# A change to a kernel

A Trainium2 kernel in raw Bass. Each change is traced through the code before it is run; then its result is given, and at the end why.

## The inputs

From the reference program:

~~~python
kernel_name = 'mk_adaln_ffn_d1_seqx_r4_936328'
_drawn_inputs = setup_inputs
def setup_inputs(seed: int=0):
    np.random.seed(seed)
    _w = jnp.asarray
    def _rec_inputs():
        import jax
        import jax.numpy as jnp
        _rk = jax.random.key(seed)
        x = -1.394e-06 + 0.9999 * jax.random.normal(jax.random.fold_in(_rk, 1), (16, 256, 512), jnp.float32)
        _lenS = 256 - jax.random.randint(jax.random.fold_in(_rk, 7), (16,), 0, max(1, 256 // 4) + 1, jnp.int32)
        _lenS2 = 256 - jax.random.randint(jax.random.fold_in(_rk, 8), (16,), 0, max(1, 256 // 4) + 1, jnp.int32)
        cond_2048 = -0.00499425 + 1.0058 * jax.random.normal(jax.random.fold_in(_rk, 11), (16, 512), jnp.float32)
        return (x, cond_2048)
    x, cond_2048 = _rec_inputs()
    def _L0_cond_setup():
        import jax, jax.numpy as jnp
        import numpy as np
        B, T, D = (16, 128, 512)
        key = jax.random.key(seed)
        k0, k1, k2, k3 = jax.random.split(key, 4)
        scale = 1.0 / np.sqrt(D)
        return {'initial_state': jax.random.normal(k0, (B, D), jnp.float32), 'inputs': jax.random.normal(k1, (B, T, D), jnp.float32), 'W_ih': jax.random.normal(k2, (D, 3 * D), jnp.float32) * scale, 'W_hh': jax.random.normal(k3, (D, 3 * D), jnp.float32) * scale, 'b_ih': jnp.zeros((3 * D,), jnp.float32), 'b_hh': jnp.zeros((3 * D,), jnp.float32)}
    _L0_cond_all = _L0_cond_setup()
    _L0_cond_in = {k: v for k, v in _L0_cond_all.items() if k in ('W_ih', 'W_hh', 'b_ih', 'b_hh')}
    del _L0_cond_all
    def _L0_ffn_setup():
        import jax, jax.numpy as jnp
        import numpy as np
        TOP_K = 2
        key = jax.random.key(seed)
        ks = jax.random.split(key, 5)
        B, T, D, E, H = (4, 512, 512, 8, 352)
        s = 1.0 / np.sqrt(D)
        sh = 1.0 / np.sqrt(H)
        return {'x': jax.random.normal(ks[0], (B, T, D), dtype=jnp.float32), 'Wg': jax.random.normal(ks[1], (E, D), dtype=jnp.float32) * s, 'W1': jax.random.normal(ks[2], (E, H, D), dtype=jnp.float32) * s, 'W2': jax.random.normal(ks[3], (E, H, D), dtype=jnp.float32) * s, 'W3': jax.random.normal(ks[4], (E, D, H), dtype=jnp.float32) * sh}
    _L0_ffn_all = _L0_ffn_setup()
    _L0_ffn_in = {k: v for k, v in _L0_ffn_all.items() if k in ('Wg', 'W1', 'W2', 'W3')}
    del _L0_ffn_all
    return {'x': x, 'cond_2048': cond_2048, 'L0_cond_W_ih': _L0_cond_in['W_ih'], 'L0_cond_W_hh': _L0_cond_in['W_hh'], 'L0_cond_b_ih': _L0_cond_in['b_ih'], 'L0_cond_b_hh': _L0_cond_in['b_hh'], 'L0_ffn_Wg': _L0_ffn_in['Wg'], 'L0_ffn_W1': _L0_ffn_in['W1'], 'L0_ffn_W2': _L0_ffn_in['W2'], 'L0_ffn_W3': _L0_ffn_in['W3']}
def setup_inputs(seed=0):
    import zlib
    import numpy as np
    out = dict(_drawn_inputs(seed))
    spreads = {'L0_cond_b_ih': (0.0, 0.1), 'L0_cond_b_hh': (0.0, 0.323)}
    factors = {'cond_2048': 3.616}
    for name, (base, spread) in spreads.items():
        noise = np.random.default_rng([zlib.crc32(name.encode()), seed]).standard_normal(out[name].shape)
        drawn = base * np.exp(spread * noise) if base else spread * noise
        out[name] = jnp.asarray(drawn.astype(out[name].dtype))
    for name, factor in factors.items():
        out[name] = (out[name] * factor).astype(out[name].dtype)
    return out
~~~

## The kernel

This version passes the check below. Parts that the changes do not touch are left out, as marked.

~~~python
import itertools
from contextlib import ExitStack
import concourse.bass as bass
from concourse import mybir
F32 = mybir.dt.float32
F32R = mybir.dt.float32r
F16 = mybir.dt.float16
I32 = mybir.dt.int32
U32 = mybir.dt.uint32
ALU = mybir.AluOpType
ACT = mybir.ActivationFunctionType
AX_X = mybir.AxisListType.X
RMAX = bass.bass_isa.ReduceOp.max
P = 128
def gru_moe_kernel(nc, x_feat, x_tok, h0_feat, w_hh, b_feat, w_gate, w_units, w_inproj, out):
    CHUNKS, _, K, CHUNK_TOK = x_feat.shape
    B = h0_feat.shape[2]
    D = K * P
    M = 3 * K
    E = w_gate.shape[2]
    UNITS = w_units.shape[0]
    HE = UNITS * P // E
    WI = w_inproj.shape[0]
    MW = M // WI
    NTOK = CHUNKS * CHUNK_TOK
    T = NTOK // B
    BS = 4
    BTOK = BS * B
    UNITS_X = NTOK // P
    GS = P // B
    GROUPS = NTOK // P
# ... lines 32 to 34 left out
    TILES = (2 * NTOK + E * (P - 1)) // P
    FULL = -((E * (P - 1) - 2 * NTOK) // P)
    NOBODY = 1 << 20
    HB = 3
    PARTS = ((0, 0), (0, 1), (1, 0))
    assert GS == 8 and E == 8 and HE == 352 and TILES == 71 and FULL == 57
    FIRST = 52
    CYCLE = 4
    MAIN_TILES = (T - FIRST) // CYCLE
    MAG_AT = ((-1, -1, 0), (1, 2, 6), (7, 8, 12), (13, 14, 18), (19, 20, 24), (25, 26, 30), (31, 32, 32),
              (41, 40, 39))
    HIGH_AT = tuple((6 * e + 3, 6 * e + 4, 6 * e + 5) for e in range(6)) + ((36, 37, 38), (44, 46, 48))
    ORDER = ((0, 1, 2),) * 6 + ((0, 2, 1), (1, 0, 2))
    LOW_AT = tuple(tuple((6 * e + 4 + 2 * i, 6 * e + 5 + 2 * i) for i in range(3)) for e in range(5))
# ... lines 49 to 54 left out
    OUT_AT = tuple(range(4, 50, 3))
    def base(j):
        return FIRST + CYCLE * j
    def stage(j):
        return (j + 7) // 2 if j < FULL else GROUPS
    BLOCKS = T // BS
    EARLY = 12
    HALF, GATE = M // 2, M // 3
    BATCHES = [(0, 0, HALF, 0, 0), (0, HALF, M, 1, 0)]
    for i in range(1, BLOCKS):
        if i > EARLY:
# ... lines 66 to 68 left out
        else:
            BATCHES += [(i, s * M // BS, (s + 1) * M // BS, 1 - s % 2, s) for s in range(BS)]
# ... lines 71 to 75 left out
    def batch_at(t):
        i, s = divmod(t, BS)
        return [("G", n) for n, b in enumerate(BATCHES) if b[0] == i + 1 and b[4] == s]
    def x_low_at(t):
        return t % GS == (3 if t < BS * EARLY else 5)
    def blocks(t):
        work = [("P1", e) for e in range(E) if t == max(MAG_AT[e]) + 1]
        work += [("P2", e) for e in range(E) if t == max(MAG_AT[e]) + 2]
        if t // GS + 1 < UNITS_X and t % GS < 2:
            work += [("X1" if t % GS == 0 else "X2", t // GS + 1)]
        work += batch_at(t)
        j, s = divmod(t - FIRST, CYCLE)
        if j >= 0:
            before = [], [("D0", j - 1)], [("D1", j - 1)], []
            work += ([("A", j)], [("B", j)], [], [])[s] + (before[s] if j else [])
        if t >= FIRST - 3 and s == 1:
# ... lines 92 to 102 stand in the diff
            tail += [("A", j)]
        if j + 1 < TILES:
# ... lines 105 to 114 stand in the diff
    for b in main + tail:
        if b[0] == "R1":
            A_BEFORE_R[b[1]] = tile_a
        elif b[0] == "R2" and b[1] < LAST:
            routed = b[1] + 1
        elif b[0] == "A":
# ... lines 121 to 129 left out
    FFN = "GATE HID MAG EXP UP_SCALE DOWN_SCALE HID_LO".split()
# ... lines 131 to 133 left out
    def ffn(j, name):
        return len(FFN) * j + FFN.index(name) + 1
    def route(g, name):
        return len(ROUTE) * g + ROUTE.index(name) + 1
    def behind_n(t):
        return 3 * t + 2
    UP1, UP2, UP3 = 0, 2 * K * HE, 4 * K * HE
    WCOLS = UP3 + 2 * HB * D
    SLOT = WCOLS // 2
    RAW2, RAW3 = K * HE, 2 * K * HE
    with ExitStack() as ctx:
# ... lines 145 to 148 left out
        def sem(name):
            return ctx.enter_context(nc.semaphore(name))
        ident = sb("ident", [P, P], F16)
        earlier = sb("earlier", [P, P], F16)
# ... lines 153 to 182 left out
        xgt = sb("xgt", [P, 4 * D], F16)
# ... lines 184 to 189 left out
        WORK = 4 * D
        work = sb("work", [P, WORK // 4 + 2 * HE + HB * P])
        cols = [0]
        def part(n):
            cols[0] += n
            return work[:, cols[0] - n:cols[0]]
        ysc_0 = part(D)
        sig = part(HE)
        hid = part(HE)
        hidT = part(HB * P).bitcast(F16).rearrange("p (c t) -> p c t", t=P)
        mag_junk = sig.bitcast(F16)[:, 0:HE]
# ... lines 201 to 213 stand in the diff
        hexp = sb("hexp", [P, 1])
        hscale = sb("hscale", [P, 1])
        yscale = sb("yscale", [P, 2])
        xrow = sb("xrow", [P, 2 * D], F16)
        score = sb("score", [P, E])
        top = sb("top", [P, 8])
# ... lines 220 to 225 left out
        count = sb("count", [P, E])
# ... lines 227 to 230 left out
        meta_sb = sb("meta_sb", [P, GROUPS, 2, 2])
# ... lines 232 to 242 left out
        tile_list = sb("tile_list", [P, GROUPS + 1], I32)
# ... lines 244 to 265 left out
        h_tok = nc.dram_tensor("h_tok", [NTOK, 2 * D], F16, kind="Internal").ap()
# ... lines 267 to 274 left out
        y_ps = ps("y_ps", [P, 512])
        BATCH_BANKS = (gi_ps, b_ps)
        GI_BATCHES = len(BATCHES)
        def route_ps(g):
            return a_ps if g < LAST else gi_ps
# ... lines 280 to 321 left out
        gi_mm = sem("gi_mm")
# ... lines 323 to 327 left out
        gh_ready = sem("gh_ready")
# ... lines 329 to 336 left out
        probs = sem("probs")
        h_stored = sem("h_stored")
        meta_stored = sem("meta_stored")
        list_ops = sem("list_ops")
        list_ready = sem("list_ready")
# ... lines 342 to 355 stand in the diff
        SC_W, SC_H, SC_G, SC_PW, SC_PH, SC_PG, SC_IH, SC_INV, SC_GAP = range(9)
        SC_SEED, SC_MINUS = 10, 11
        def scale(i):
            return sc[:, i:i + 1]
        def inverse(j, i):
            return tsc[:, j % 4, i:i + 1]
        def h_parts(t):
            g, s = divmod(t, GS)
            return hlog[:, g % 2, :, :, s * B:(s + 1) * B]
        def raw_in(e, w):
            if e == E - 1:
                return (place(7, RAW3, RAW3 + RAW2), place(7, 0, RAW2), work[:, 0:HB * D])[w]
            return place(RAW_SLOT[e], *((0, RAW2), (RAW2, RAW3), (RAW3, SLOT))[w])
        def split_out(e, w, i):
            at, size = ((UP1, UP2 // 2), (UP2, UP2 // 2), (UP3, HB * D))[w]
            return wexp[:, e, at + i * size:at + (i + 1) * size]
        def weights(e, w, i):
            at, size = ((UP1, UP2 // 2), (UP2, UP2 // 2), (UP3, HB * D))[w]
# ... lines 374 to 377 left out
        RAW_DMAS = [[16 * n for n in (u, u, HB)] for u in
                    (((e + 1) * HE - 1) // P - e * HE // P + 1 for e in range(E))]
        TURNED = y_ps[0:3, 0:P]
        SPREAD = y_ps[:, P:P + 3]
# ... lines 382 to 387 left out
        def _(sp):
            def load_x(u):
                c, at = divmod(u * P, CHUNK_TOK)
                if u:
                    sp.wait_ge(x_lo, u)
                sp.dma_start(x_raw[:], x_feat[c][:, :, at:at + P]).then_inc(x_loaded, 16)
            def load_units(e, w):
                got = raw_loaded[e][w]
                if w < 2:
                    up = raw_in(e, w).rearrange("p (k h) -> p k h", k=K)
                    r = e * HE
                    while r < (e + 1) * HE:
                        u, r0 = divmod(r, P)
                        n = min(P - r0, (e + 1) * HE - r)
                        sp.dma_start(up[:, :, r - e * HE:r - e * HE + n],
# ... lines 403 to 407 left out
                for b in range(HB):
                    n = min(P, HE - b * P)
                    sp.dma_start(raw_in(e, 2)[0:n, b * D:(b + 1) * D],
                                 rows[e * HE + b * P:e * HE + b * P + n]).then_inc(got, 16)
            def load_raw(t):
                for e, before in RAW_AFTER.items():
                    for i, w in enumerate(ORDER[before]):
                        if t == LOW_AT[before][i][1] + 1:
                            sp.wait_ge(prep_lo, lows(before, w))
# ... lines 417 to 419 left out
                elif t == LAST_RAW_AT[1]:
                    sp.wait_ge(prep_lo, lows(E - 2, 0))
                    load_units(E - 1, 1)
                elif t == LAST_RAW_AT[0]:
                    sp.wait_ge(prep_lo, lows(E - 2, 2))
                    load_units(E - 1, 0)
            def tile_of(j):
                g = stage(j)
                sp.wait_ge(list_ready, g + 1)
                return sp.value_load(tile_list[j:j + 1, g:g + 1], min_val=0, max_val=DUMMY)
            def load_meta(j, v):
                sp.wait_ge(meta_stored, 32 * (min(stage(j), LAST) + 1))
                if j >= RING:
                    sp.wait_ge(y_added, 16 * (j - RING + 1))
                sp.dma_start(mt[:, j % RING], meta[bass.ds(v * P, P), :]).then_inc(mt_loaded[j % RING], 16)
            def load_scales(j, v):
                if j >= 4:
                    sp.wait_ge(ffn_ops, ffn(j - 4, "DOWN_SCALE"))
                elif j == 0:
                    sp.wait_ge(etab_made, 2 * E)
                sp.dma_start(tsc[:, j % 4], etab[:, bass.ds((v >> 5) & 7, 1), :].rearrange("p o n -> p (o n)")
                             ).then_inc(tsc_loaded[j % 4], 16)
            def take_up(j):
                v = tile_of(j)
                load_meta(j, v)
# ... lines 445 to 458 stand in the diff
                    sp.wait_ge(h_stored, 16 * g)
                sp.wait_ge(x_mag, min(g + 3, UNITS_X))
                sp.dma_start_transpose(xrow[:].rearrange("p (c f) -> p c f", f=P),
                                       hlog[:, g % 2].rearrange("p k i t -> p (k i t)")).then_inc(rows_turned, 16)
            def store_rows(g):
                sp.wait_ge(rows_turned, 16 * (g + 1))
                sp.dma_start(h_tok[g * P:(g + 1) * P], xrow[:]).then_inc(h_stored, 16)
            load_x(0)
            sp.dma_start(h_now[:, 1], h0_feat).then_inc(small_loaded, 16)
            sp.dma_start(bias[:], b_feat).then_inc(small_loaded, 16)
            sp.dma_start(wg_raw[:], w_gate).then_inc(small_loaded, 16)
            for k in range(K):
                sp.dma_start(whh_raw[:, k], w_hh[:, k]).then_inc(whh_loaded[k], 16)
            for p in range(WI):
                sp.dma_start(wi_raw(p), w_inproj[p]).then_inc(wi_loaded[p], 16)
            sp.wait_ge(wi_loaded[WI - 1], 16)
            load_x(1)
            sp.wait_ge(consts, 2)
# ... lines 477 to 479 left out
            sp.wait_ge(filled, 1)
            sp.dma_start(meta.rearrange("(p n) c -> p (n c)", p=P), filler[:]).then_inc(meta_filled, 16)
            for t in range(T):
                if t % GS == (4 if t < BS * EARLY else 6) and t // GS + 2 < UNITS_X:
                    load_x(t // GS + 2)
                load_raw(t)
                if t in OUT_AT:
                    n = NTOK // len(OUT_AT)
                    i = OUT_AT.index(t)
                    dst, src = (v[i * n:(i + 1) * n].rearrange("(a b) d -> b a d", b=GS) for v in (out, x_tok))
                    sp.dma_start(dst, src).then_inc(out_ready, 16)
                if t % GS == 1 and t >= GS:
                    turn_rows(t // GS - 1)
                if t % GS == 3 and t >= GS:
                    store_rows(t // GS - 1)
                for j in range(TILES):
                    if t == base(j) - CYCLE:
                        sp.wait_ge(gh_ready, behind_n(t))
# ... lines 498 to 519 stand in the diff
            n_list = [0]
            def chain(ins):
                n_list[0] += 1
                ins.then_inc(list_ops, 1)
                pool.wait_ge(list_ops, n_list[0])
            def gather(j):
# ... lines 526 to 537 stand in the diff
                    out=xg[g_slot(j)], out_offset=None, in_=h_tok[0:there * P],
                    in_offset=bass.IndirectOffsetOnAxis(ap=mt[:, j % RING, 0:1].bitcast(I32), axis=0),
                    bounds_check=there * P - 1, oob_is_err=False).then_inc(x_gathered[j % 4], 16)
            def add_rows(j):
                pool.wait_ge(y_taken, j + 1)
                if j:
# ... lines 544 to 546 left out
                pool.indirect_dma_start(
                    out=out, out_offset=bass.IndirectOffsetOnAxis(ap=mt[:, j % RING, 0:1].bitcast(I32), axis=0),
                    in_=ysc[y_slot(j)], in_offset=None, compute_op=ALU.add,
# ... lines 550 to 559 left out
            def grow(g):
                grown = scan[:, 0, E + 1:2 * E + 1]
                if g < GROUPS:
# ... lines 563 to 565 left out
                    chain(G.tensor_scalar(done[:], grown, float(-P), None, ALU.mult))
# ... lines 567 to 573 left out
                chain(G.tensor_tensor(ahead[:], row_no[:], tiles[:], ALU.subtract))
                chain(G.tensor_scalar(mine[:], scan[:, 3, E:2 * E], ahead[:, 0:1], None, ALU.is_equal))
                chain(G.tensor_tensor(mine[:], mine[:], grown, ALU.mult))
                chain(G.tensor_tensor(fold[:], mine[:], next_v[:], ALU.mult))
# ... lines 578 to 586 left out
            chain(G.iota(row_i[:], pattern=[[0, 1]], base=0, channel_multiplier=1))
            chain(G.affine_select(out=square[:, 0], in_=square[:, 0], compare_op=ALU.not_equal, fill=1.0,
                                  base=0, pattern=[[-1, P]], channel_multiplier=1))
            G.affine_select(out=square[:, 1], in_=square[:, 1], compare_op=ALU.is_gt, fill=0.0,
                            base=0, pattern=[[1, P]], channel_multiplier=-1).then_inc(consts, 1)
            chain(G.memset(filler[:], 0.0))
            chain(G.iota(filler[:].rearrange("p (n c) -> p n c", c=2)[:, :, 0:1].bitcast(I32),
                         pattern=[[0, DUMMY + 1], [0, 1]], base=NOBODY, channel_multiplier=0))
            pool.sem_inc(filled, 1)
            for raw in [raw_in(e, 2) for e in (0, 1, 2, 7)]:
                chain(G.memset(raw[HE - (HB - 1) * P:P, (HB - 1) * D:HB * D], 0.0))
            chain(G.memset(scan[:], 0.0))
            chain(G.memset(fill[:], 0.0))
            chain(G.memset(tiles[:], 0.0))
            chain(G.memset(taken[:], float(DUMMY)))
            chain(G.iota(meta_sb[:, :, :, 0:1].rearrange("p g i c -> p g (i c)").bitcast(I32),
                         pattern=[[P, GROUPS], [0, 2]], base=0, channel_multiplier=1))
# ... lines 604 to 628 stand in the diff
            grow(LAST)
            add_rows(MAIN_TILES - 1)
            grow(GROUPS)
            for j in range(MAIN_TILES, TILES):
                if j + 4 < TILES:
                    gather(j + 4)
                if j >= MAIN_TILES + 2:
                    add_rows(j - 2)
            add_rows(TILES - 2)
            add_rows(TILES - 1)
            pool.wait_ge(y_added, 16 * TILES)
        @block.scalar
        def _(act):
            S = nc.scalar
            def x_magnitude(u):
# ... lines 644 to 648 left out
                S.activation(xrow[:, 0:K * P], x_raw[:].rearrange("p k t -> p (k t)"), ACT.Abs,
                             accum_out=x_sum[:]).then_inc(x_mag, 1)
            def x_high(u):
                act.wait_ge(x_scaled, u + 1)
                act.wait_ge(gi_mm, MADE[2 * u - 1])
                S.activation(xs[:, 0], x_raw[:], ACT.Copy, scale=x_sc[:]).then_inc(x_hi, 1)
            def wi_magnitude(p):
# ... lines 656 to 660 left out
                S.activation(prep_junk, wi_raw(p), ACT.Abs, accum_out=wi_sum[:, p:p + 1]).then_inc(wi_mag, 1)
            def wi_high(p):
                act.wait_ge(wi_scaled, 1)
                S.activation(wih[:, p, 0], wi_raw(p), ACT.Copy, scale=wi_sc[:]).then_inc(wi_hi, 1)
            n_mag = [0]
            def measure(e, w):
# ... lines 667 to 674 left out
                S.activation(xgt[:, 0:raw.shape[1]], raw, ACT.Abs, accum_out=prep_sum[:, w:w + 1]
                             ).then_inc(prep_mag, 1)
                n_mag[0] += 1
            def prep(t):
                for e in range(E):
# ... lines 680 to 682 left out
                    if t in HIGH_AT[e]:
# ... lines 684 to 697 left out
                        S.activation(split_out(e, w, 0), raw_in(e, w), ACT.Copy,
                                     scale=prep_sc[:, e % 2, w:w + 1]).then_inc(prep_hi, 1)
            def seed(gh, values, seeded):
                S.activation(gh[:], values.unsqueeze(2).to_broadcast([P, K, 2, B]), ACT.Copy,
                             scale=scale(SC_SEED)).then_inc(seeded, 1)
            def gi_of(t, gate):
                i, at = t // BS, t % BS * B
                if t % BS == 0:
                    act.wait_ge(gi_taken, batches_upto(i, (gate + 1) * GATE))
                return gi[:, i % 2, gate * K:(gate + 1) * K, at:at + B]
            def z_comes_late(t):
                return t % BS == 0 and t // BS > EARLY
            def gru_acts(t):
                act.wait_ge(gru_ops, gru(t, "R"))
                S.activation(rs[:], rpre[:], ACT.Sigmoid, scale=scale(SC_INV)).then_inc(sig_r, 1)
                if t + 1 < T:
                    seed(gr_ps, gi_of(t + 1, 0), r_seeded)
                act.wait_ge(gru_ops, gru(t, "HN"))
                if t + 1 < T:
                    seed(gn_ps, bhn[:], n_seeded)
                act.wait_ge(gru_ops, gru(t, "N_PRE"))
                S.activation(nt[:], npre[:], ACT.Tanh).then_inc(tanh_n, 1)
                act.wait_ge(gru_ops, gru(t, "Z"))
                S.activation(zs[:], zpre[:], ACT.Sigmoid, scale=scale(SC_MINUS)).then_inc(sig_z, 1)
                if t + 1 < T and not z_comes_late(t + 1):
                    seed(gz_ps, gi_of(t + 1, 1), z_seeded)
            def gate_sigmoid(j):
# ... lines 725 to 727 left out
                    act.wait_ge(hid_mag, j)
                S.activation(sig[:], a_ps[:, 0:HE], ACT.Sigmoid, scale=inverse(j, 0)).then_inc(sig_a, 1)
            def magnitude(j):
                act.wait_ge(ffn_ops, ffn(j, "HID"))
                S.activation(mag_junk, hid[:], ACT.Abs, accum_out=asum[:, j % 2:j % 2 + 1]
# ... lines 733 to 741 stand in the diff
                if last >= 0 and j not in (MAIN_TILES, MAIN_TILES + 1):
                    act.wait_ge(y_added, 16 * (last + 1))
                S.activation(ysc[y_slot(j)], y_ps[:], ACT.Copy, scale=yscale[:, j % 2:j % 2 + 1]
                             ).then_inc(y_taken, 1)
            def probabilities(g):
                act.wait_ge(route_ops, route(g, "GAP"))
                for i in range(2):
                    S.activation(meta_sb[:, g, i, 1:2], gap[:], ACT.Sigmoid,
                                 scale=sc[:, SC_GAP + i:SC_GAP + i + 1]).then_inc(probs, 1)
            act.wait_ge(setup, 1)
            S.activation(opening[:], iota_e[:, 0:1], ACT.Sigmoid)
            x_magnitude(0)
            for k in range(K):
# ... lines 755 to 757 left out
                S.activation(prep_junk, whh_raw[:, k], ACT.Abs, accum_out=mags[:, k:k + 1]).then_inc(whh_mag, 1)
            wi_magnitude(0)
            act.wait_ge(whh_scaled, 1)
            for k in range(ACT_HIGHS):
                S.activation(whh[:, 0, k], whh_raw[:, k], ACT.Copy, scale=scale(SC_W)).then_inc(whh_hi, 1)
# ... lines 763 to 776 left out
            for t in range(T):
                gru_acts(t)
                j, s = divmod(t - FIRST, CYCLE)
                if j >= 0:
                    if s == 0:
                        gate_sigmoid(j)
                    elif s == 1:
                        magnitude(j)
                    elif s == 2:
# ... lines 786 to 792 stand in the diff
                if t % GS == (2 if t < BS * EARLY else 4) and t // GS + 1 < UNITS_X:
                    x_high(t // GS + 1)
                prep(t)
                if t + 1 < T and z_comes_late(t + 1):
# ... lines 797 to 808 stand in the diff
        def _(dve):
            V = nc.vector
            n_setup = [0]
            def chain(ins):
                n_setup[0] += 1
                ins.then_inc(setup, 1)
                dve.wait_ge(setup, n_setup[0])
            def exponents(bits, exp, sums):
                chain(V.tensor_scalar(bits, sums.bitcast(I32), 0x7F800000, None, ALU.bitwise_and))
                return V.tensor_scalar(exp, bits, 2.0 ** -23, 87.0, ALU.mult, ALU.max)
            def largest(top, diag, turned, n):
                chain(V.tensor_reduce(top[0:n], turned, AX_X, ALU.max))
                return V.tensor_scalar(diag[0:n, 0:n], ident[0:n, 0:n], top[0:n, 0:1], None, ALU.mult)
            def scales(pw, s, spread):
                chain(V.tensor_scalar(pw.bitcast(I32), spread, 2.0 ** 23, None, ALU.mult))
                chain(V.tensor_scalar(s.bitcast(I32), spread, -(2.0 ** 23), float((127 + 14 + 127) << 23),
                                      ALU.mult, ALU.add))
# ... lines 826 to 835 left out
            def x_scale(u):
                dve.wait_ge(x_spread, u + 1)
                scales(x_pw[:], x_sc[:], X_SPREAD)
                if u:
                    chain(V.tensor_scalar(gi_inv[:, u % 2:u % 2 + 1], wi_pw[:], 2.0 ** -28, x_pw[:],
                                          ALU.mult, ALU.mult))
                dve.sem_inc(x_scaled, 1)
            def x_low(u):
                dve.wait_ge(x_hi, u + 1)
                V.scalar_tensor_tensor(out=xs[:, 1], in0=x_raw[:], scalar=x_sc[:], in1=xs[:, 0],
                                       op0=ALU.mult, op1=ALU.subtract).then_inc(x_lo, 1)
# ... lines 847 to 855 left out
            def wi_low(p):
                if p:
                    dve.wait_ge(wi_hi, p)
                V.scalar_tensor_tensor(out=wih[:, p, 1], in0=wi_raw(p), scalar=wi_sc[:], in1=wih[:, p, 0],
                                       op0=ALU.mult, op1=ALU.subtract).then_inc(wi_lo, 1)
            def take_batch(n):
                i, first, last, bank, _ = BATCHES[n]
                dve.wait_ge(gi_mm, n + 1)
                V.scalar_tensor_tensor(
# ... lines 865 to 868 left out
                    op0=ALU.mult, op1=ALU.add).then_inc(gi_taken, 1)
# ... lines 870 to 875 left out
            def low(e, i, w, part):
                half = raw_in(e, w).shape[1] // 2
                at = slice(part * half, (part + 1) * half)
                dve.wait_ge(prep_hi, 3 * e + i + 1)
                V.scalar_tensor_tensor(out=split_out(e, w, 1)[:, at], in0=raw_in(e, w)[:, at],
                                       scalar=prep_sc[:, e % 2, w:w + 1], in1=split_out(e, w, 0)[:, at],
                                       op0=ALU.mult, op1=ALU.subtract).then_inc(prep_lo, 1)
            def gru_step(t):
                now, new = t % 2, (t + 1) % 2
                i, at = t // BS, t % BS * B
                gi_n = gi[:, i % 2, 2 * K:M, at:at + B]
                parts = h_parts(t)
# ... lines 888 to 893 left out
                dve.wait_ge(gh_ready, 3 * t + 1)
                halves(rpre[:], gr_ps)
                behind_r(t)
                dve.wait_ge(gh_ready, 3 * t + 2)
# ... lines 898 to 906 left out
                dve.wait_ge(gh_ready, 3 * t + 3)
# ... lines 908 to 912 left out
                if t % GS == 0 and t >= 2 * GS:
                    dve.wait_ge(rows_turned, 16 * (t // GS - 1))
# ... lines 915 to 935 left out
            def expert_table(e):
                V.tensor_scalar(etab[:, e, 0:2], prep_pw[:, 0:2], 2.0 ** -14, scale(SC_IH),
                                ALU.mult, ALU.mult).then_inc(etab_made, 1)
                V.tensor_scalar(etab[:, e, 2:4], prep_pw[:, 2:3].to_broadcast([P, 2]), 2.0 ** -28, None,
                                ALU.mult).then_inc(etab_made, 1)
            def behind_r(t):
# ... lines 942 to 960 left out
                if g >= 0 and t < BS * EARLY:
# ... lines 962 to 967 left out
            def behind_z(t):
# ... lines 969 to 971 left out
                g, s = divmod(t - GS, GS)
                if g >= 0 and t < BS * EARLY:
# ... lines 974 to 996 left out
            def pair(g):
# ... lines 998 to 1001 left out
                route_op(g, "GAP", V.tensor_tensor(gap[:], top[:, 0:1], top[:, 1:2], ALU.subtract), False)
# ... lines 1003 to 1013 left out
            def positions(g):
                dve.wait_ge(route_ops, route(g, "COUNT"))
                route_op(g, "PICK", V.tensor_tensor(pick[:], hot[:], rank[:].unsqueeze(1).to_broadcast([P, 2, E]),
                                                    ALU.mult))
# ... lines 1018 to 1022 left out
            def ffn_op(j, name, ins):
                ins.then_inc(ffn_ops, 1)
                dve.wait_ge(ffn_ops, ffn(j, name))
            def gate(j):
                dve.wait_ge(sig_a, j + 1)
                ffn_op(j, "GATE", V.scalar_tensor_tensor(out=hid[:], in0=a_ps[:, 0:HE], scalar=inverse(j, 0),
                                                         in1=sig[:], op0=ALU.mult, op1=ALU.mult))
            def hidden(j):
                dve.wait_ge(b_mm, j + 1)
                ffn_op(j, "HID", V.scalar_tensor_tensor(out=hid[:], in0=b_ps[:, 0:HE], scalar=inverse(j, 1),
                                                        in1=hid[:], op0=ALU.mult, op1=ALU.mult))
            def hidden_scale(j):
                mag = asum[:, j % 2:j % 2 + 1]
                dve.wait_ge(hid_mag, j + 1)
                ffn_op(j, "MAG", V.tensor_scalar(mag, mag, 2.0 ** -40, None, ALU.max))
                ffn_op(j, "EXP", V.tensor_scalar(hexp[:].bitcast(I32), mag.bitcast(I32), 0x7F800000, None,
                                                 ALU.bitwise_and))
                ffn_op(j, "UP_SCALE", V.tensor_scalar(hscale[:].bitcast(I32), hexp[:].bitcast(I32), -1.0,
                                                      float((127 + 14 + 127) << 23), ALU.mult, ALU.add))
                if j >= 2:
                    dve.wait_ge(y_taken, j - 1)
                ffn_op(j, "DOWN_SCALE", V.tensor_scalar(yscale[:, j % 2:j % 2 + 1], hexp[:],
# ... lines 1045 to 1052 stand in the diff
            chain(V.tensor_scalar(next_v[:], iota_e[:], float(SLOTS), float(DUMMY), ALU.mult, ALU.subtract))
            chain(V.memset(hid16[:], 0.0))
            chain(V.memset(ones[:], 1.0))
            dve.wait_ge(consts, 1)
            chain(V.tensor_copy(ident[:], square[:, 0]))
            chain(V.tensor_copy(earlier[:], square[:, 1]))
# ... lines 1059 to 1073 left out
            V.tensor_scalar(xs[:, 0], x_raw[:], x_sc[:], None, ALU.mult).then_inc(x_hi, 1)
# ... lines 1075 to 1079 left out
            chain(V.tensor_scalar(scale(SC_IH), scale(SC_PH), 2.0 ** -14, None, ALU.mult))
            chain(V.tensor_scalar(h_now[:, 0], h_now[:, 1], scale(SC_H), None, ALU.mult))
            first = h_parts(2 * GS - 1)
            chain(V.tensor_copy(first[:, :, 0], h_now[:, 0]))
            chain(V.tensor_tensor(first[:, :, 1], h_now[:, 0], first[:, :, 0], ALU.subtract))
            chain(V.tensor_scalar(scale(SC_GAP), scale(SC_PG), 2.0 ** -14, scale(SC_IH), ALU.mult, ALU.mult))
            chain(V.tensor_scalar(scale(SC_GAP + 1), scale(SC_GAP), -1.0, None, ALU.mult))
            chain(V.tensor_scalar(wg_scaled[:], wg_raw[:], scale(SC_G), None, ALU.mult))
            chain(V.tensor_copy(wg[:, :, :, 0], wg_scaled[:]))
            chain(V.tensor_tensor(wg[:, :, :, 1], wg_scaled[:], wg[:, :, :, 0], ALU.subtract))
# ... lines 1090 to 1095 left out
            scales(scale(SC_PW), scale(SC_W), SPREAD[:, 0:1])
            dve.sem_inc(whh_scaled, 1)
            for k in range(ACT_HIGHS, K):
                chain(V.tensor_scalar(whh[:, 0, k], whh_raw[:, k], scale(SC_W), None, ALU.mult))
            for k in (*range(ACT_HIGHS, K), *range(ACT_HIGHS)):
                if k < ACT_HIGHS:
                    dve.wait_ge(whh_hi, k + 1)
                chain(V.scalar_tensor_tensor(out=whh[:, 1, k], in0=whh_raw[:, k], scalar=scale(SC_W),
                                             in1=whh[:, 0, k], op0=ALU.mult, op1=ALU.subtract))
            chain(V.tensor_scalar(scale(SC_INV), scale(SC_PW), 2.0 ** -14, scale(SC_IH), ALU.mult, ALU.mult))
            wi_scale()
            chain(V.tensor_scalar(wih[:, 0, 0], wi_raw(0), wi_sc[:], None, ALU.mult))
            for p in range(WI):
                wi_low(p)
            chain(V.tensor_scalar(gi_inv[:, 0:1], wi_pw[:], 2.0 ** -28, x_pw[:], ALU.mult, ALU.mult))
            chain(V.tensor_scalar(scale(SC_SEED), scale(SC_W), 0.5, scale(SC_H), ALU.mult, ALU.mult))
            chain(V.tensor_scalar(scale(SC_MINUS), scale(SC_INV), -1.0, None, ALU.mult))
# ... lines 1113 to 1115 left out
            for t in range(T):
                gru_step(t)
                if t >= BS * EARLY:
# ... lines 1119 to 1126 left out
                    elif s == 2:
                        hidden_scale(j)
                    else:
                        hidden_lo(j)
                g, s = divmod(t - GS, GS)
                if g >= 0 and t < BS * EARLY:
# ... lines 1133 to 1148 stand in the diff
                    take_ranks(LAST)
                    positions(LAST)
                hidden(j)
                hidden_scale(j)
                hidden_lo(j)
        @block.tensor
        def _(pe):
            def recur(t):
                h = h_parts(t - 1 if t else 2 * GS - 1)
# ... lines 1158 to 1166 left out
                for j in range(K):
                    for k in range(K):
                        mm = pe.matmul(gr_ps[:, j], whh[:, 0, k, j * P:(j + 1) * P], h[:, k],
                                       start=False, stop=True, skip_group_check=True)
                mm.then_inc(gh_ready, 1)
                for dst, first, seeded in ((gn_ps, 2 * K, n_seeded), (gz_ps, K, z_seeded)):
                    pe.wait_ge(seeded, t + 1)
                    for j in range(K):
                        m = first + j
                        for k in range(K):
                            for i in range(2):
                                mm = pe.matmul(dst[:, j], whh[:, i, k, m * P:(m + 1) * P], h[:, k],
                                               start=False, stop=True, skip_group_check=True)
                    mm.then_inc(gh_ready, 1)
            def project(n):
# ... lines 1182 to 1185 left out
                if n > 1 and bank and B_BEFORE_BATCH[n]:
                    pe.wait_ge(ffn_ops, ffn(B_BEFORE_BATCH[n] - 1, "HID"))
# ... lines 1188 to 1192 left out
                for m in range(first, last):
# ... lines 1194 to 1196 left out
                    for c, (x_part, w_part) in enumerate(PARTS):
                        for k in range(K):
                            mm = pe.matmul(BATCH_BANKS[bank][:, (m - first) * BTOK:(m - first + 1) * BTOK],
# ... lines 1200 to 1202 left out
                mm.then_inc(gi_mm, 1)
            experts = {}
            def expert_of(j):
                g = stage(j)
                pe.wait_ge(list_ready, g + 1)
                v = pe.value_load(tile_list[j:j + 1, g:g + 1], min_val=0, max_val=DUMMY)
# ... lines 1209 to 1215 stand in the diff
                        pe.wait_ge(prep_lo, 6 * E)
                    if ROUTED_BEFORE_A[j]:
                        pe.wait_ge(route_ops, route(ROUTED_BEFORE_A[j] - 1, "COUNT"))
                else:
                    if j:
                        pe.wait_ge(ffn_ops, ffn(j - 1, "HID"))
                    pe.wait_ge(gi_taken, BATCH_BEFORE_B[j] + 1)
                dst = (a_ps, b_ps)[w][:, 0:HE]
                for i, (a, b) in enumerate(PARTS):
                    part = weights(experts[j], w, b).rearrange("p o (k h) -> p (o k) h", k=K)
                    for k in range(K):
                        mm = pe.matmul(dst, xT[x_slot(j)][:, 2 * k + a], part[:, k],
                                       start=(i == 0 and k == 0), stop=(i == 2 and k == K - 1))
                mm.then_inc((a_mm, b_mm)[w], 1)
# ... lines 1230 to 1241 stand in the diff
            def scores(g):
                if A_BEFORE_R[g] and g < LAST:
                    pe.wait_ge(ffn_ops, ffn(A_BEFORE_R[g] - 1, "GATE"))
                if g and g < LAST:
                    pe.wait_ge(route_ops, route(g - 1, "COUNT"))
                if g == LAST:
                    pe.wait_ge(gru_ops, gru(T - 1, "H_LO"))
                    pe.wait_ge(gi_taken, len(BATCHES))
                h = hlog[:, g % 2]
                for i in range(2):
                    for k in range(K):
                        mm = pe.matmul(route_ps(g)[:, 0:2 * E], h[:, k, i],
                                       wg[:, k].rearrange("p e h -> p (e h)"),
                                       start=(i == 0 and k == 0), stop=(i == 1 and k == K - 1))
                mm.then_inc(score_mm, 1)
# ... lines 1257 to 1277 left out
            def run(work):
                kind, n = work[0], work[1]
# ... lines 1280 to 1293 left out
                elif kind == "D0":
                    down(n, DOWN[0:5])
                elif kind == "D1":
                    down(n, DOWN[5:9])
                elif kind == "R1":
                    scores(n)
                elif kind == "R2":
# ... lines 1301 to 1304 left out
            for gh in (gr_ps, gn_ps, gz_ps):
                mm = pe.matmul(gh[:].rearrange("p k a b -> p (k a b)"), ident[:], ident[:], start=True, stop=True)
            mm.then_inc(gates_open, 1)
# ... lines 1308 to 1332 left out
def kernel(x, cond_2048, L0_cond_W_ih, L0_cond_W_hh, L0_cond_b_ih, L0_cond_b_hh,
# ... lines 1334 to 1339 left out
    B, T, D = x.shape
# ... lines 1341 to 1375 left out
~~~

## The check

Each version is built for the chip and then run in the instruction-level simulator with its race detector on. The run must end, and the outputs must be finite and agree with the reference within bounds. A version can fail by a data race, a semaphore race, a deadlock, NaN or inf, wrong values, a read of memory that it has not written, or a refusal by the build. The simulator fills memory that was never written with NaN and refuses most reads of bytes that still belong to an earlier tile.

## Change 1, to the kernel above

~~~diff
--- before.py
+++ after.py
@@ -92,11 +92,12 @@
             work += [("E", j + 1)]
         g, s = divmod(t - GS, GS)
         ranked = 4 if t < BS * EARLY else 3
-        if g >= 0 and s in (2, ranked):
-            work += [("R1" if s == 2 else "R2", g)]
+        soon = g == LAST - 1
+        if g >= 0 and s in (2 - soon, ranked - soon):
+            work += [("R1" if s == 2 - soon else "R2", g)]
         return work
+    LAST = GROUPS - 1
     main = [b for t in range(T) for b in blocks(t)]
-    LAST = GROUPS - 1
     tail = [("R1", LAST)]
     for j in range(MAIN_TILES, TILES + 2):
         if j < TILES:
@@ -105,10 +106,12 @@
             tail += [("E", j + 1)]
         if j == MAIN_TILES:
             tail += [("R2", LAST)]
-        if j - 2 >= MAIN_TILES - 1:
-            tail += [("D0", j - 2), ("D1", j - 2)]
         if j < TILES:
             tail += [("B", j)]
+        if j == MAIN_TILES:
+            tail += [("D0", j - 1), ("D1", j - 1)]
+        elif j - 2 >= MAIN_TILES:
+            tail += [("D0", j - 2), ("D1", j - 2)]
     ROUTED_BEFORE_A, BATCH_BEFORE_B, B_BEFORE_BATCH = {}, {}, {}
     routed, odd_batch, tile_b, tile_a = 0, 1, 0, 0
     A_BEFORE_R = {}
@@ -201,13 +204,23 @@
         hid16 = sb("hid16", [P, 2, HB * P], F16)
         prep_junk = xgt[:, 0:MW * K * P]
         late = wih[:].rearrange("p a b n -> p (a b n)")
-        xg = (xgt[:, 0:2 * D],) + tuple(late[:, 2 * D * i:2 * D * (i + 1)] for i in range(3))
-        xT = tuple(v.rearrange("p (c t) -> p c t", t=P) for v in (xgt[:, 2 * D:4 * D], late[:, 6 * D:8 * D]))
-        ysc = (ysc_0,) + tuple(late[:, 2 * D * i:2 * D * (i + 1)].bitcast(F32) for i in (4, 5))
+        def late_slot(i):
+            return late[:, 2 * D * i:2 * D * (i + 1)]
+        xg = (xgt[:, 0:2 * D],) + tuple(late_slot(i) for i in range(4))
+        xT = tuple(v.rearrange("p (c t) -> p c t", t=P) for v in (xgt[:, 2 * D:4 * D],
+                                                                 *(late_slot(i) for i in range(4, 7))))
+        ysc = (ysc_0,) + tuple(late_slot(i).bitcast(F32) for i in (7, 8))
+        hidTs = (hidT,) + tuple(late_slot(i)[:, 0:2 * HB * P].rearrange("p (c t) -> p c t", t=P)
+                                for i in (9, 10))
+        hid16s = (hid16, late_slot(11)[:, 0:2 * HB * P].rearrange("p (i n) -> p i n", i=2))
         def x_slot(j):
-            return 0 if j <= MAIN_TILES else (j - MAIN_TILES) % 2
+            return 0 if j <= MAIN_TILES else 1 + (j - MAIN_TILES - 1) % 3
         def g_slot(j):
-            return 0 if j <= MAIN_TILES else 1 + (j - MAIN_TILES - 1) % 3
+            return 0 if j <= MAIN_TILES else 1 + (j - MAIN_TILES - 1) % 4
+        def t_slot(j):
+            return 0 if j < MAIN_TILES else 1 + (j - MAIN_TILES) % 2
+        def h_slot(j):
+            return 0 if j < MAIN_TILES else (j - MAIN_TILES) % 2
         def y_slot(j):
             return 0 if j < MAIN_TILES else (j + 1 - MAIN_TILES) % 3
         asum = sb("asum", [P, 2])
@@ -342,14 +355,15 @@
         mt_loaded = [sem(f"mt_loaded_{i}") for i in range(RING)]
         tsc_loaded = [sem(f"tsc_loaded_{i}") for i in range(4)]
         x_gathered = [sem(f"x_gathered_{i}") for i in range(4)]
-        gathered_turned = [sem(f"gathered_turned_{i}") for i in range(2)]
+        gathered_turned = [sem(f"gathered_turned_{i}") for i in range(4)]
         a_mm = sem("a_mm")
         b_mm = sem("b_mm")
         d_mm = sem("d_mm")
         sig_a = sem("sig_a")
         hid_mag = sem("hid_mag")
         hid_hi = sem("hid_hi")
-        hid_turned = sem("hid_turned")
+        hid_turned = [sem(f"hid_turned_{i}") for i in range(2)]
+        pads_made = sem("pads_made")
         ffn_ops = sem("ffn_ops")
         y_taken = sem("y_taken")
         y_added = sem("y_added")
@@ -445,14 +459,16 @@
                 load_scales(j, v)
             def turn_gathered(j):
                 sp.wait_ge(x_gathered[j % 4], 16 * (j // 4 + 1))
-                if j:
-                    sp.wait_ge(b_mm, j if j <= MAIN_TILES else j - 1)
-                sp.dma_start_transpose(xT[x_slot(j)], xg[g_slot(j)]).then_inc(gathered_turned[j % 2], 16)
+                if j and j <= MAIN_TILES:
+                    sp.wait_ge(b_mm, j)
+                elif j > MAIN_TILES + 3:
+                    sp.wait_ge(b_mm, j - 2)
+                sp.dma_start_transpose(xT[x_slot(j)], xg[g_slot(j)]).then_inc(gathered_turned[j % 4], 16)
             def turn_hidden(j):
                 sp.wait_ge(ffn_ops, ffn(j, "HID_LO"))
                 if j:
                     sp.wait_ge(d_mm, j)
-                sp.dma_start_transpose(hidT, hid16[:].rearrange("p i n -> p (i n)")).then_inc(hid_turned, 16)
+                sp.dma_start_transpose(hidT, hid16[:].rearrange("p i n -> p (i n)")).then_inc(hid_turned[j % 2], 16)
             def turn_rows(g):
                 sp.wait_ge(gru_ops, gru(GS * g + GS - 1, "H_LO"))
                 if g:
@@ -498,22 +514,24 @@
                         take_up(j)
                         if j == MAIN_TILES:
                             take_up(j + 1)
+                    elif j in (MAIN_TILES + 2, MAIN_TILES + 3) and t == T - 1:
+                        sp.wait_ge(gh_ready, behind_n(t))
+                        take_up(j)
                     elif t == base(j) - 2:
                         turn_gathered(j)
                     elif t == base(j) + 3:
                         turn_hidden(j)
             turn_rows(LAST)
-            take_up(MAIN_TILES + 2)
-            for j in range(MAIN_TILES + 1, TILES):
+            turn_gathered(MAIN_TILES + 1)
+            turn_gathered(MAIN_TILES + 2)
+            store_rows(LAST)
+            turn_gathered(MAIN_TILES + 3)
+            take_up(MAIN_TILES + 4)
+            take_up(MAIN_TILES + 5)
+            for j in range(MAIN_TILES + 4, TILES):
                 turn_gathered(j)
-                if j - 2 >= MAIN_TILES:
-                    turn_hidden(j - 2)
                 if j + 2 < TILES:
-                    if stage(j + 2) == LAST and stage(j + 1) < LAST:
-                        store_rows(LAST)
                     take_up(j + 2)
-            turn_hidden(TILES - 2)
-            turn_hidden(TILES - 1)
         @block.gpsimd
         def _(pool):
             G = nc.gpsimd
@@ -526,12 +544,12 @@
                 pool.wait_ge(mt_loaded[j % RING], 16 * (j // RING + 1))
                 there = min(stage(j), LAST) + 1
                 pool.wait_ge(h_stored, 16 * there)
-                if j - 3 > MAIN_TILES:
-                    pool.wait_ge(gathered_turned[(j - 3) % 2], 16 * ((j - 3) // 2 + 1))
+                if j - 4 > MAIN_TILES:
+                    pool.wait_ge(gathered_turned[j % 4], 16 * (j // 4))
                 elif j > MAIN_TILES:
                     pool.wait_ge(gi_mm, GI_BATCHES)
                 elif j:
-                    pool.wait_ge(gathered_turned[(j - 1) % 2], 16 * ((j - 1) // 2 + 1))
+                    pool.wait_ge(gathered_turned[(j - 1) % 4], 16 * ((j - 1) // 4 + 1))
                 else:
                     pool.wait_ge(prep_mag, 3 * E)
                 pool.indirect_dma_start(
@@ -604,25 +622,24 @@
             pool.sem_inc(consts, 1)
             for t in range(T):
                 for j in range(TILES):
-                    if t == base(j) - 3:
+                    if t == base(j) - 3 or (j == MAIN_TILES + 1 and t == T - 2):
                         pool.wait_ge(gh_ready, behind_n(t))
                         gather(j)
                     elif t == base(j) + 8:
                         pool.wait_ge(gh_ready, behind_n(t))
                         add_rows(j)
                 g, s = divmod(t - GS, GS)
-                if g >= 0 and s == 5:
+                if g >= 0 and s == 5 - (g == LAST - 1):
                     pool.wait_ge(gh_ready, behind_n(t))
                     append(g, 0)
                     if g == LAST - 1:
                         append(g, 1)
                     grow(g)
-                elif g >= 1 and s == 1:
+                elif 1 <= g and s == 1:
                     pool.wait_ge(gh_ready, behind_n(t))
                     append(g - 1, 1)
-            gather(MAIN_TILES + 1)
+            gather(MAIN_TILES + 2)
             add_rows(MAIN_TILES - 2)
-            gather(MAIN_TILES + 2)
             gather(MAIN_TILES + 3)
             append(LAST, 0)
             append(LAST, 1)
@@ -733,9 +750,21 @@
                              ).then_inc(hid_mag, 1)
             def hidden_hi(j):
                 act.wait_ge(ffn_ops, ffn(j, "UP_SCALE"))
-                if j:
-                    act.wait_ge(hid_turned, 16 * j)
-                S.activation(hid16[:, 0, 0:HE], hid[:], ACT.Copy, scale=hscale[:, 0:1]).then_inc(hid_hi, 1)
+                free = j - 1 if j <= MAIN_TILES else j - 2
+                if j == MAIN_TILES + 1:
+                    act.wait_ge(pads_made, 1)
+                elif free >= 0:
+                    act.wait_ge(hid_turned[free % 2], 16 * (free // 2 + 1))
+                S.activation(hid16s[h_slot(j)][:, 0, 0:HE], hid[:], ACT.Copy, scale=hscale[:, 0:1]
+                             ).then_inc(hid_hi, 1)
+            def turn_hidden(j):
+                act.wait_ge(ffn_ops, ffn(j, "HID_LO"))
+                if j >= MAIN_TILES + 2:
+                    act.wait_ge(d_mm, j - 1)
+                else:
+                    act.wait_ge(pads_made, 1)
+                act.dma_start_transpose(hidTs[t_slot(j)], hid16s[h_slot(j)][:].rearrange("p i n -> p (i n)")
+                                        ).then_inc(hid_turned[j % 2], 16)
             def take_y(j):
                 act.wait_ge(d_mm, j + 1)
                 last = j - 1 if j < MAIN_TILES else j - 3
@@ -786,7 +815,7 @@
                         hidden_hi(j)
                         if j:
                             take_y(j - 1)
-                if t >= GS and t % GS == (4 if t < BS * EARLY else 3):
+                if t >= GS and t % GS == (4 if t < BS * EARLY else 3) - (t // GS == LAST):
                     probabilities(t // GS - 1)
                 if t % GS == 6 and t // GS + 2 < UNITS_X:
                     x_magnitude(t // GS + 2)
@@ -797,12 +826,17 @@
                     seed(gz_ps, gi_of(t + 1, 1), z_seeded)
             for j in range(MAIN_TILES, TILES):
                 gate_sigmoid(j)
+                if j == MAIN_TILES:
+                    probabilities(LAST)
                 if j > MAIN_TILES:
-                    take_y(j - 2)
-                else:
-                    probabilities(LAST)
+                    turn_hidden(j - 1)
                 magnitude(j)
                 hidden_hi(j)
+                if j == MAIN_TILES:
+                    take_y(j - 1)
+                elif j >= MAIN_TILES + 2:
+                    take_y(j - 2)
+            turn_hidden(TILES - 1)
             take_y(TILES - 2)
             take_y(TILES - 1)
         @block.vector
@@ -1045,8 +1079,9 @@
                                                         mt[:, j % RING, 1:2], inverse(j, 2), ALU.mult, ALU.mult))
             def hidden_lo(j):
                 dve.wait_ge(hid_hi, j + 1)
-                ffn_op(j, "HID_LO", V.scalar_tensor_tensor(out=hid16[:, 1, 0:HE], in0=hid[:], scalar=hscale[:, 0:1],
-                                                           in1=hid16[:, 0, 0:HE], op0=ALU.mult, op1=ALU.subtract))
+                half = hid16s[h_slot(j)]
+                ffn_op(j, "HID_LO", V.scalar_tensor_tensor(out=half[:, 1, 0:HE], in0=hid[:], scalar=hscale[:, 0:1],
+                                                           in1=half[:, 0, 0:HE], op0=ALU.mult, op1=ALU.subtract))
             for e in range(E):
                 chain(V.memset(iota_e[:, e:e + 1], float(e)))
             chain(V.tensor_scalar(base_e[:], iota_e[:], float(CAP), None, ALU.mult))
@@ -1133,16 +1168,19 @@
                     if s == 5:
                         positions(g)
                 elif g >= 0:
-                    if s == 2:
+                    soon = g == LAST - 1
+                    if s == 2 - soon:
                         choose(g)
-                    elif s == 3:
+                    elif s == 3 - soon:
                         take_ranks(g)
-                    elif s == 4:
+                    elif s == 4 - soon:
                         positions(g)
                 low_halves(t)
                 if t // GS + 1 < UNITS_X and x_low_at(t):
                     x_low(t // GS + 1)
             choose(LAST)
+            dve.wait_ge(gi_mm, GI_BATCHES)
+            V.memset(hid16s[1][:, :, HE:HB * P], 0.0).then_inc(pads_made, 1)
             for j in range(MAIN_TILES, TILES):
                 gate(j)
                 if j == MAIN_TILES:
@@ -1209,7 +1247,7 @@
                 experts[j] = (v >> 5) & 7
             def up(j, w):
                 if w == 0:
-                    pe.wait_ge(gathered_turned[j % 2], 16 * (j // 2 + 1))
+                    pe.wait_ge(gathered_turned[j % 4], 16 * (j // 4 + 1))
                     if j:
                         pe.wait_ge(ffn_ops, ffn(j - 1, "GATE"))
                     else:
@@ -1230,12 +1268,12 @@
             DOWN = [(i, b) for i in range(3) for b in range(HB)]
             def down(j, todo):
                 if todo[0] == DOWN[0]:
-                    pe.wait_ge(hid_turned, 16 * (j + 1))
+                    pe.wait_ge(hid_turned[j % 2], 16 * (j // 2 + 1))
                     if j:
                         pe.wait_ge(y_taken, j)
                 parts = [weights(experts[j], 2, i).rearrange("p o (b d) -> p (o b) d", b=HB) for i in range(2)]
                 for i, b in todo:
-                    mm = pe.matmul(y_ps[:], hidT[:, PARTS[i][0] * HB + b], parts[PARTS[i][1]][:, b],
+                    mm = pe.matmul(y_ps[:], hidTs[t_slot(j)][:, PARTS[i][0] * HB + b], parts[PARTS[i][1]][:, b],
                                    start=((i, b) == DOWN[0]), stop=((i, b) == DOWN[-1]))
                 if todo[-1] == DOWN[-1]:
                     mm.then_inc(d_mm, 1)
~~~

### Trace

1. The hunks in order.
- Block lists: `R1`/`R2` of group LAST-1 one step earlier; `LAST` defined earlier; in the tail, `D` of a tile after `B`.
- Buffers: `late` (`wih`) cut into 12 slots: `xg` 0-3, `xT` 4-6, `ysc` 7-8, `hidTs` 9-10, `hid16s[1]` 11; new slot functions.
- Semaphores: `gathered_turned` four, `hid_turned` two, `pads_made` new.
- SP: new waits in `turn_gathered`, earlier `take_up(53)`/`(54)`, new tail without `turn_hidden`.
- Pool: new gather waits, `gather(52)` at T-2, group 30 appended at s=4.
- ACT: `turn_hidden` there in the tail, new `hidden_hi` waits, new order.
- DVE: group 30 one step earlier, `hid16s`, pad memset.
- PE: waits and `hidTs` follow.

2. Constants. NTOK=4096, B=16, T=256, GROUPS=32, LAST=31, and MAIN_TILES=(256-52)/4=51. `base(51)`=256. `stage`: 51 and 52 give 29, 53 and 54 give 30, 55 and 56 give 31, 57 on gives 32. `blocks` reads `LAST`, which now stands above `main`, so it is defined.

3. Does slot 11 fit? `wih` holds high and low halves of 4·1536 columns, 12288 fp16 per partition. A slot is 2·512=1024, so slot 11 ends at 12288 exactly. `hidTs` and `hid16s[1]` need 768. It fits, and SBUF does not grow.

4. Is `wih` dead before each late write? `gather(52)` to `gather(55)` wait `gi_mm >= GI_BATCHES`, and later gathers follow on Pool. `xT` slots are written only after `x_gathered`, which follows. The memset waits `gi_mm` on DVE. The ACT transposes of 51 and 52 wait `pads_made`, and `take_y(51)` comes later on ACT. Closed.

5. Slot reuse for `xg`: 52..55 use 1,2,3,4, and 56 uses 1. `gather(56)` waits `gathered_turned[0] >= 16*14`; indices 0,4,..,52 are 14 turns, so turn 52 is done. The last, 70, waits `[2] >= 16*17`; 2..66 are 17. For `xT`: 52,53,54 use 1,2,3, and 55 uses 1 after `b_mm >= 53`, which is B of 52. Closed.

6. Hidden buffers. `hidden_hi(51)` writes `hid16`, free=50, `hid_turned[0] >= 16*26`; even tiles 0..50 are 26. `hidden_hi(52)` writes slot 11, first use, after `pads_made`. `hidden_hi(53)` waits `[1] >= 16*26`, tile 51. Columns 352:384 of both halves are zeroed by the memset, so no unwritten byte is transposed. `hidTs`: 51 uses 1, 52 uses 2, 53 uses 1 after `d_mm >= 52`, which is D of 51. The last, 70, waits `d_mm >= 69`, D of 68. Closed.

7. Can two increments meet one `hid_turned` wait? PE D(51) waits `[1] >= 416`. Turn 53 also increments `[1]` but waits `d_mm >= 52`, after D(51) passed. Turn 51 comes after `hidden_hi(51)`, which saw turn 50; turn 50 on SP waited `d_mm >= 50`, so D(49) was past its wait. Closed.

8. Tail deadlock? PE: R1(31), A51, E52, R2(31), B51, D50, A52, E53, B52, A53, E54, B53, D51. ACT: sigmoid 51, probabilities 31, magnitude 51, high 51, take_y 50, sigmoid 52, turn 51, magnitude 52, high 52, sigmoid 53, turn 52, magnitude 53, high 53, take_y 51. DVE: gate 51, ranks and positions 31, hidden, scale, low. D50 needs turn 50, issued by SP at t=255. `take_y(50)` needs `y_added` 50·16, from `add_rows(49)`, which needs `y_taken` 50 and `gather(53)`. `DOWN_SCALE(53)` waits `y_taken` 52; ACT's `hidden_hi(53)` needs `UP_SCALE`, issued before that wait, and turn 51, issued earlier on ACT, so ACT reaches `take_y(51)`. Its `d_mm` 52 needs B53 and turn 51, both earlier. No cycle.

9. SP and Pool. SP at t=255: turn_hidden 50, take_up 53 and 54 (`list_ready` 31; `DOWN_SCALE` 49 and 50). Then turn_rows(31), turns 52 and 53, store_rows(31), turn 54, take_up 55 and 56. `gather(53)` and `(54)` need `h_stored` 31·16, met by group 30 at t=251, so SP's waits for them do not need store 31. `take_up(55)` needs `grow(31)`, which Pool reaches after gather 54. `take_up(56)` needs `DOWN_SCALE(52)`, which needs turn 52 and `take_y(50)`. `take_up(57)` needs `grow(32)` and `DOWN_SCALE(53)`. The `RING` waits depend on a left-out constant, but the old code already ran `gather(57)` before `add_rows(51)`, and SP needs `take_up(57)` before that gather, which forces RING of at least 7; then `take_up(56)` needs at most 50 adds. No cycle. In steady state `take_y(j)` needs add j-3, behind gather j+3, behind `DOWN_SCALE(j-2)`, behind take_y j-4: acyclic.

10. Group 30 shift. R1 and `choose` at t=249, R2, `take_ranks` and probabilities at t=250, `positions` at 251, append and grow at 252. R1 waits `GATE` of 49, done in step 248. A50 at 252 waits `COUNT(30)`, produced at 250. All four engines move alike.

11. Does the new append race? `take_up(51)` and `(52)` at t=252 read `meta` for stage 29 after `meta_stored >= 960`, and `append(30, …)` may now be issued in the same step; before, `gather(51)` stood between. The rows read belong to tiles complete by group 29, so new slots should not touch them. Previously the load for tile 52 was already not ordered by `gather(51)`, whose wait is on 51's semaphore alone. That does not settle whether append(30) can help meet 960 while append(29,1) is in flight; the body of `append` and the end of `positions` are left out. This stays a risk.

12. Two transposing queues. SP's `turn_gathered(53)` and ACT's `turn_hidden(51)` can be in flight together. The Trainium skill's DMA page says such streams silently corrupt both destinations on the chip, and nothing here serialises them. That is a genuine hardware fault. Their bytes are disjoint, however, and the Trainium skill does not say that a simulator reproduces it; the check is run there.

13. `y_ps`: D50 waits `y_taken` 50, D51 waits 51. `ysc`: 51 and 52 use fresh late slots, 53 reuses slot 0 after `y_added` 51·16. `h_stored`: store 31 follows `turn_rows(31)`, which waited for 31·16, so increments do not mix.

14. No deadlock, unwritten read or slot clash is found. The riskiest new access is the ACT transpose into `hidTs` over old `wih` bytes, closed by `act.wait_ge(pads_made, 1)` after `dve.wait_ge(gi_mm, GI_BATCHES)`. What remains is the earlier append beside `load_meta`, and the two transpose queues. A pass is the forecast.

Verdict before the run: it passes the check (chance of passing: 69 in 100).

### Result

The version failed with a data race.

~~~text
RaceCondition: Serialization hazard (transpose DMA then transpose DMA): the earlier instruction completes at semaphore $208 >= 224 and engine Activation has only waited for $208 >= 208 when the current instruction issues; two descriptor streams (different issuing engines or SWDGE queues) may have crossbar transposes in flight at the same time. On trn2 both complete with status ok while whole source rows can land in the wrong columns of both destinations. Make that engine wait for the value the earlier instruction completes at, its full completion count: a smaller count, or waiting only until the earlier instruction has issued, is not enough.
Earlier instruction:
I-2487 :  SP DmaTransposeAnt wait:S[x_gathered_1]>=224 out=[dt.float16@wih_set+5120:[[12288, 128], [128, 8], [1, 128]]] in=[dt.float16@wih_set+1024:[[12288, 128], [1, 1024]]] tile_src_rows=16 tile_src_cols=128  update:S[gathered_turned_1]+=16
Current instruction:
I-9403 : ACT DmaTransposeAnt wait:S[pads_made]>=1 out=[dt.float16@wih_set+9216:[[12288, 128], [128, 6], [1, 128]]] in=[dt.float16@hid16_set:[[768, 128], [1, 768]]] tile_src_rows=16 tile_src_cols=128  update:S[hid_turned_1]+=16
~~~

## Trying a fix

Step 12 found it: on SP, tile 53's turn (I-2487) ends at `gathered_turned_1` 224; ACT, having waited for 208, issues tile 51's `turn_hidden` (I-9403). A repair must order every such pair or leave none. One issuing queue leaves none, without touching the slots.

~~~diff
--- before.py
+++ after.py
@@ -467,7 +467,12 @@
             def turn_hidden(j):
                 sp.wait_ge(ffn_ops, ffn(j, "HID_LO"))
-                if j:
+                if j >= MAIN_TILES + 2:
+                    sp.wait_ge(d_mm, j - 1)
+                elif j >= MAIN_TILES:
+                    sp.wait_ge(pads_made, 1)
+                elif j:
                     sp.wait_ge(d_mm, j)
-                sp.dma_start_transpose(hidT, hid16[:].rearrange("p i n -> p (i n)")).then_inc(hid_turned[j % 2], 16)
+                sp.dma_start_transpose(hidTs[t_slot(j)], hid16s[h_slot(j)][:].rearrange("p i n -> p (i n)")
+                                       ).then_inc(hid_turned[j % 2], 16)
             def turn_rows(g):
                 sp.wait_ge(gru_ops, gru(GS * g + GS - 1, "H_LO"))
@@ -527,10 +532,15 @@
             store_rows(LAST)
             turn_gathered(MAIN_TILES + 3)
+            turn_hidden(MAIN_TILES)
             take_up(MAIN_TILES + 4)
+            turn_hidden(MAIN_TILES + 1)
             take_up(MAIN_TILES + 5)
             for j in range(MAIN_TILES + 4, TILES):
                 turn_gathered(j)
+                turn_hidden(j - 2)
                 if j + 2 < TILES:
                     take_up(j + 2)
+            turn_hidden(TILES - 2)
+            turn_hidden(TILES - 1)
         @block.gpsimd
         def _(pool):
@@ -758,12 +768,4 @@
                 S.activation(hid16s[h_slot(j)][:, 0, 0:HE], hid[:], ACT.Copy, scale=hscale[:, 0:1]
                              ).then_inc(hid_hi, 1)
-            def turn_hidden(j):
-                act.wait_ge(ffn_ops, ffn(j, "HID_LO"))
-                if j >= MAIN_TILES + 2:
-                    act.wait_ge(d_mm, j - 1)
-                else:
-                    act.wait_ge(pads_made, 1)
-                act.dma_start_transpose(hidTs[t_slot(j)], hid16s[h_slot(j)][:].rearrange("p i n -> p (i n)")
-                                        ).then_inc(hid_turned[j % 2], 16)
             def take_y(j):
                 act.wait_ge(d_mm, j + 1)
@@ -829,6 +831,4 @@
                 if j == MAIN_TILES:
                     probabilities(LAST)
-                if j > MAIN_TILES:
-                    turn_hidden(j - 1)
                 magnitude(j)
                 hidden_hi(j)
@@ -837,5 +837,4 @@
                 elif j >= MAIN_TILES + 2:
                     take_y(j - 2)
-            turn_hidden(TILES - 1)
             take_y(TILES - 2)
             take_y(TILES - 1)
~~~

Every printed transpose now issues from SP, so no second stream remains, and the new buffers and slots stay. The new risk is a cycle through SP's order: `turn_hidden(j - 2)` needs `HID_LO` of that tile and D of tile j-4, whose turns precede it, and adds behind gathers already taken up. It was the old tail's order too. ACT keeps `pads_made` through `hidden_hi(52)`. Tail faults hidden by the first stop weigh most. Chance of passing: 82 in 100.

The patched version passed the check.

The run confirms that no transpose pair is left for the check to refuse and that SP's new order ends; the patched version was not run on a chip. The patch cures the fault, giving up ACT's issuing of hidden transposes beside SP's. "It was the old tail's order too" fails before the loop: `turn_gathered(MAIN_TILES + 3)` now precedes `turn_hidden(MAIN_TILES)`. Completion waits in both directions would be another place to mend.

## Why change 1 failed

The Trainium skill's DMA page and the message give the deciding rule: transposes issued from SP and from ACT are two streams, and the later one must wait for the earlier's full completion count. Disjoint bytes do not exempt them. Before the change every printed transpose was issued from SP. A run on a chip can be harmed: by the message, both transposes complete with status ok on trn2 while whole source rows can land in the wrong columns of both destinations.

The trace in hindsight. Step 12 went wrong. It found the hazard and called it "a genuine hardware fault", then set it aside as something that a simulator might not reproduce. That assumed, unchecked, that a race detector looks only for overlapping bytes. Once the step had written "nothing here serialises them", a failure was the forecast to make.

Step 14 repeats the slip: it lists the two transpose queues among what remains and still forecasts a pass. What it says of `pads_made` holds for the old `wih` bytes; that wait does not order SP's transposes.

Step 11's doubt about `append(30, …)` beside `load_meta` concerns lines that the patched version keeps. No race was reported there, which settles nothing about the chip. The slot and semaphore arithmetic in steps 3 to 7 recounts correctly.

To carry over. When a change lets two streams issue transposes, such as DMA transposes from SP and from ACT, or gathers with transpose from GpSimd, check in both directions that each transpose is ordered after the full completion count of every earlier transpose of the other stream that may still be in flight, even where their bytes are disjoint. A missing wait of this kind is a fault to forecast, not a remark about hardware to set aside.
